# A change to a kernel

A Trainium2 kernel in Tile for eight cores. Each change is traced through the code before it is run; then its result is given, and at the end why.

## The inputs

From the reference program:

~~~python
kernel_name = 'mk_macaron_d2_jaxref_r8_16af80'
~~~

The reference program's inputs, by name, type and shape, before any split over the cores:

~~~text
L0_attn_x: bfloat16 [4, 1024, 128]
L0_attn_Wqkv: bfloat16 [384, 128]
L0_attn_Wout: bfloat16 [128, 128]
L0_attn_bout: bfloat16 [128]
L0_ffn_router_w: bfloat16 [8, 128]
L0_ffn_expert_bias: bfloat16 [8]
L0_ffn_w1: bfloat16 [8, 256, 128]
L0_ffn_w3: bfloat16 [8, 256, 128]
L0_ffn_w2: bfloat16 [8, 128, 256]
L0_ffn_sw1: bfloat16 [2, 256, 128]
L0_ffn_sw3: bfloat16 [2, 256, 128]
L0_ffn_sw2: bfloat16 [2, 128, 256]
L1_attn_in_proj_weight: bfloat16 [3072, 128]
L1_attn_in_proj_bias: bfloat16 [3072]
L1_attn_out_proj_weight: bfloat16 [128, 1024]
L1_attn_out_proj_bias: bfloat16 [128]
L1_ffn_w_gate: bfloat16 [352, 128]
L1_ffn_w_up: bfloat16 [352, 128]
L1_ffn_w_down: bfloat16 [128, 352]
~~~

## The kernel

This version passes the check below.

~~~python
import numpy as np
import ml_dtypes
import concourse.bass as bass
from concourse import mybir
F32 = mybir.dt.float32
BF16 = mybir.dt.bfloat16
F16 = mybir.dt.float16
I32 = mybir.dt.int32
ACT = mybir.ActivationFunctionType
ALU = mybir.AluOpType
AX = mybir.AxisListType
GROUPS = [list(range(8))]
BIG = -1.0e30
STAGE = 99
def input_shard_spec():
    return {}
def kernel(tc, ins, outs):
    nc = tc.nc
    out = outs[0]
    V, S, G, T = nc.vector, nc.scalar, nc.gpsimd, nc.tensor
    bf = ml_dtypes.bfloat16
    ident = np.eye(128, dtype=np.float32)
    mk = np.full((8, 128, 128), BIG, np.float32)
    for r in range(8):
        for R in range(8):
            for ii in range(16):
                for qq in range(16):
                    if ii < qq or (ii == qq and R <= r):
                        mk[r, qq::32, R * 16 + ii] = 0.0
    eye16 = np.zeros((128, 4, 16), np.float32)
    for g in range(4):
        for q in range(16):
            eye16[32 * g + q, :, q] = 1.0
    neg = np.full((128, 128), BIG, np.float32)
    for t in range(128):
        for s in range(128):
            if t % 32 == s % 32:
                neg[t, s] = 0.0
    mneg = np.zeros((128, 2), np.float32)
    for p in range(128):
        c = (p % 32) // 8
        mneg[p, 0] = -1.0 if c % 2 else 0.0
        mneg[p, 1] = -1.0 if c >= 2 else 0.0
    rowsel = np.kron(np.eye(4, dtype=np.float32), np.ones((32, 1), np.float32))
    cb = np.concatenate([ident, neg, eye16.reshape(128, 64), np.tile(ident, (1, 4))], axis=1)
    cb_d = nc.inline_tensor(cb.astype(bf), name="cbf")
    cf = np.concatenate([ident, mneg, np.zeros((128, 2)), np.full((128, 4), -0.5, np.float32),
                         np.tile(-1e-6 * np.arange(8, dtype=np.float32), (128, 1)), np.ones((128, 128)), rowsel], axis=1)
    qmask = np.zeros((32, 8, 128), np.float32)
    for j in range(8):
        for q in range(128):
            if q < 16 * j:
                qmask[16, j, q] = 1.0
            elif q < 16 * j + 16:
                qmask[q - 16 * j, j, q] = 1.0
    qm_d = nc.inline_tensor(qmask.reshape(32, 1024).astype(bf), name="cqm")
    kre_d = nc.dram_tensor("kre_keep", [4, 128, 4096], BF16)
    cf_d = nc.inline_tensor(cf.astype(np.float32), name="cf32")
    mk_d = nc.inline_tensor(mk.astype(bf), name="cmask")
    import contextlib
    with contextlib.ExitStack() as ctx:
        P1 = ctx.enter_context(tc.sbuf_pool(name="one", bufs=1))
        PW = ctx.enter_context(tc.sbuf_pool(name="work", bufs=2))
        PG = ctx.enter_context(tc.sbuf_pool(name="gate", bufs=4))
        PS = ctx.enter_context(tc.psum_pool(name="ps", bufs=1))
        cnt = [0]
        def nm(s):
            cnt[0] += 1
            return f"{s}{cnt[0]}"
        def psA(dt=F32):
            return PS.tile([128, 1024], dt, name=nm("pa"), tag="a", bufs=2)
        def psB(dt=F32):
            return PS.tile([128, 512 if dt == F32 else 1024], dt, name=nm("pb"), tag="b", bufs=2)
        def psC():
            return PS.tile([128, 512], F32, name=nm("pc"), tag="c", bufs=2)
        SHARE = {"kall0": "w1n", "kall1": "w3n", "kall2": "w2n", "qT": "kall3", "kT5": "w1n", "v5": "w3n", "oT": "w2n", "every": "w1n", "of": "vmine0", "x5T": "k40"}
        def one(shape, dt, name):
            return P1.tile(shape, dt, name=name, tag=SHARE.get(name, name))
        pid = nc.sync.partition_id()
        x0 = one([128, 4, 128], BF16, "x0")
        nc.sync.dma_start(
            out=x0[:], in_=ins["L0_attn_x"][:, :, :].rearrange("b (i r) d -> i b r d", r=8)[:, :, bass.ds(pid, 1), :].rearrange("i b r d -> i b (r d)"))
        cbt = one([128, cb.shape[1]], BF16, "cbt")
        cft = one([128, cf.shape[1]], F32, "cft")
        nc.sync.dma_start(out=cbt[:], in_=cb_d[:, :])
        nc.sync.dma_start(out=cft[:], in_=cf_d[:, :])
        idb = cbt[:, 0:128]
        negm = cbt[:, 128:256]
        eye16t = cbt[:, 256:320]
        id4 = cbt[:, 320:832]
        idf = cft[:, 0:128]
        mnegk = cft[:, 128:129]
        mnegq = cft[:, 129:130]
        mhalf = cft[:, 132:136]
        tiebrk = cft[:, 136:144]
        idf_ones = cft[:, 144:145]
        rsel = cft[:, 272:276]
        w1n = one([128, 10, 2, 128], BF16, "w1n")
        w3n = one([128, 10, 2, 128], BF16, "w3n")
        w2n = one([128, 10, 256], BF16, "w2n")
        def ld(t, key, lo, n, pat):
            nc.sync.dma_start(out=t[:, lo:lo + n], in_=ins[key][:, :, :].rearrange(pat, **({"c": 2} if "c" in pat else {})))
        rwn = one([8, 128], BF16, "rwn")
        nc.sync.dma_start(out=rwn[:], in_=ins["L0_ffn_router_w"][:, :])
        ebb = one([128, 8], BF16, "ebb")
        nc.sync.dma_start(out=ebb[:], in_=ins["L0_ffn_expert_bias"][:].unsqueeze(0).broadcast_to([128, 8]))
        for e in range(0, 8, 2):
            nc.sync.dma_start(out=w1n[:, 2 + e:4 + e], in_=ins["L0_ffn_w1"][e:e + 2].rearrange("e (p c) d -> p e c d", c=2))
            nc.sync.dma_start(out=w3n[:, 2 + e:4 + e], in_=ins["L0_ffn_w3"][e:e + 2].rearrange("e (p c) d -> p e c d", c=2))
            nc.sync.dma_start(out=w2n[:, 2 + e:4 + e], in_=ins["L0_ffn_w2"][e:e + 2].rearrange("e d h -> d e h"))
        ld(w1n, "L0_ffn_sw1", 0, 2, "e (p c) d -> p e c d")
        ld(w3n, "L0_ffn_sw3", 0, 2, "e (p c) d -> p e c d")
        ld(w2n, "L0_ffn_sw2", 0, 2, "e d h -> d e h")
        wqkvn = one([128, 3, 128], BF16, "wqkvn")
        nc.sync.dma_start(out=wqkvn[:], in_=ins["L0_attn_Wqkv"][:, :].rearrange("(c p) d -> p c d", p=128))
        won = one([128, 128], BF16, "won")
        nc.sync.dma_start(out=won[:], in_=ins["L0_attn_Wout"][:, :])
        boutb = one([128, 128], BF16, "boutb")
        nc.sync.dma_start(out=boutb[:], in_=ins["L0_attn_bout"][:].unsqueeze(0).broadcast_to([128, 128]))
        mkt = one([128, 128], BF16, "mkt")
        nc.sync.dma_start(out=mkt[:], in_=mk_d[:, :, :][bass.ds(pid, 1), :, :].rearrange("r p k -> p (r k)"))
        wgn = one([128, 3, 128], BF16, "wgn")
        wun = one([128, 3, 128], BF16, "wun")
        for t, k in ((wgn, "L1_ffn_w_gate"), (wun, "L1_ffn_w_up")):
            nc.sync.dma_start(out=t[:, 0:2], in_=ins[k][0:256].rearrange("(c p) d -> p c d", p=128))
            nc.sync.dma_start(out=t[0:96, 2], in_=ins[k][256:352])
        wdn = one([128, 352], BF16, "wdn")
        nc.sync.dma_start(out=wdn[:], in_=ins["L1_ffn_w_down"][:, :])
        wpn = one([128, 24, 128], BF16, "wpn")
        nc.sync.dma_start(out=wpn[:], in_=ins["L1_attn_in_proj_weight"][:, :].rearrange("(c p) d -> p c d", p=128))
        wopn = one([128, 1024], BF16, "wopn")
        nc.sync.dma_start(out=wopn[:], in_=ins["L1_attn_out_proj_weight"][:, :])
        ipb = one([128, 24], BF16, "ipb")
        nc.sync.dma_start(out=ipb[:], in_=ins["L1_attn_in_proj_bias"][:].rearrange("(c p) -> p c", p=128), allow_slow_non_contiguous=True)
        opbb = one([128, 128], BF16, "opbb")
        nc.sync.dma_start(out=opbb[:], in_=ins["L1_attn_out_proj_bias"][:].unsqueeze(0).broadcast_to([128, 128]))
        flip = [0]
        def evac(dst, src):
            flip[0] ^= 1
            if flip[0]:
                V.tensor_copy(dst, src)
            else:
                S.copy(dst, src)
        def ln_b(x, dst, b):
            st = PW.tile([128, 6], F32, name=nm("st"), tag="st", bufs=4)
            mv = PW.tile([128, 2], F32, name=nm("mv"), tag="mv", bufs=4)
            rs = PW.tile([128, 1], F32, name=nm("rs"), tag="rs", bufs=4)
            V.bn_stats(st[:], x[:, b, :])
            V.bn_aggr(mv[:], st[:])
            G.tensor_scalar(mv[:, 1:2], mv[:, 1:2], 1e-5, None, ALU.add)
            G.tensor_tensor(rs[:], mv[:, 1:2], mhalf[:, 0:1], ALU.pow)
            V.tensor_scalar(dst, x[:, b, :], mv[:, 0:1], rs[:], ALU.subtract, ALU.mult)
            return rs
        def ln_t(x, b, preload=None):
            xn = PW.tile([128, 128], F32, name=nm("xn"), tag="xn", bufs=4)
            rs = ln_b(x, xn[:], b)
            if preload is not None:
                junk = PW.tile([128, 1], F32, name=nm("junk"), tag="junk")
                S.activation(junk[:], rs[:], preload, scale=0.0)
            pt = psB()
            T.transpose(pt[:, 0:128], xn[:], idf)
            return pt
        xA = one([128, 4, 128], F32, "xA")
        xB = one([128, 4, 128], F32, "xB")
        xC = one([128, 4, 128], F32, "xC")
        G.tensor_copy(xA[:], x0[:])
        w1T = one([128, 10, 2, 128], BF16, "w1T")
        w3T = one([128, 10, 2, 128], BF16, "w3T")
        w2T = one([128, 10, 2, 128], BF16, "w2T")
        def prep_expert(e):
            pt = psB(BF16)
            for c in range(2):
                T.transpose(pt[:, c * 128:(c + 1) * 128], w1n[:, e, c, :], idb)
                T.transpose(pt[:, 256 + c * 128:384 + c * 128], w3n[:, e, c, :], idb)
                T.transpose(pt[:, 512 + c * 128:640 + c * 128], w2n[:, e, c::2], idb)
            evac(w1T[:, e].rearrange("p a b -> p (a b)"), pt[:, 0:256])
            evac(w3T[:, e].rearrange("p a b -> p (a b)"), pt[:, 256:512])
            evac(w2T[:, e].rearrange("p a b -> p (a b)"), pt[:, 512:768])
        rT = one([128, 8], BF16, "rT")
        ebias = one([128, 8], F32, "ebias")
        lnst = {}
        def ln_1(x, b):
            st = PW.tile([128, 6], F32, name=nm("st"), tag="st", bufs=4)
            mv = PW.tile([128, 2], F32, name=nm("mv"), tag="mv", bufs=4)
            rs = PW.tile([128, 1], F32, name=nm("rs"), tag="rs", bufs=4)
            V.bn_stats(st[:], x[:, b, :])
            V.bn_aggr(mv[:], st[:])
            G.tensor_scalar(mv[:, 1:2], mv[:, 1:2], 1e-5, None, ALU.add)
            G.tensor_tensor(rs[:], mv[:, 1:2], mhalf[:, 0:1], ALU.pow)
            lnst[b] = (mv, rs)
        def ln_2(x, b, pool):
            mv, rs = lnst[b]
            xn = PW.tile([128, 128], F32, name=nm("xn"), tag="xn", bufs=4)
            V.tensor_scalar(xn[:], x[:, b, :], mv[:, 0:1], rs[:], ALU.subtract, ALU.mult)
            lnst[b] = xn
            if pool is not None:
                ln_t2(b, pool)
        def ln_t2(b, pool):
            xn = lnst[b]
            pt = lnst[b] = pool()
            T.transpose(pt[:, 0:128], xn[:], idf)
        def ln_3(xh, xl, b):
            pt = lnst[b]
            S.copy(xh, pt[:, 0:128])
            V.tensor_tensor(xl, pt[:, 0:128], xh, ALU.subtract)
        def xhl():
            xh = PW.tile([128, 512], BF16, name=nm("xh"), tag="xh", bufs=1)
            xl = PW.tile([128, 512], BF16, name=nm("xl"), tag="xl", bufs=1)
            return xh, xl
        def ffn0(x, xo, first, pre=None):
            xh, xl = pre or xhl()
            for b in range(0 if pre is None else 4, 4):
                bs = slice(b * 128, (b + 1) * 128)
                pt = ln_t(x0 if first else x, b)
                S.copy(xh[:, bs], pt[:, 0:128])
                V.tensor_tensor(xl[:, bs], pt[:, 0:128], xh[:, bs], ALU.subtract)
            yacc = PW.tile([128, 4, 128], F32, name=nm("yacc"), tag="yacc", bufs=1)
            G.tensor_copy(yacc[:], x[:])
            cw = PW.tile([128, 4, 8], F32, name=nm("cw"), tag="cw")
            def router():
                if first:
                    ptr = psB(BF16)
                    T.transpose(ptr[:, 0:8], rwn[:], idb[0:8, 0:8])
                    V.tensor_copy(rT[:], ptr[:, 0:8])
                    V.tensor_tensor(ebias[:], ebb[:], tiebrk, ALU.add)
                pl = psB()
                for b in range(4):
                    for k, xx in enumerate((xh, xl)):
                        T.matmul(pl[:, b * 8:(b + 1) * 8], lhsT=xx[:, b * 128:(b + 1) * 128], rhs=rT[:],
                                 start=(b == 0 and k == 0), stop=(k == 1), skip_group_check=True)
                lg = PW.tile([128, 4, 8], F32, name=nm("lg"), tag="lg")
                V.tensor_tensor(lg[:], pl[:, 0:32].rearrange("p (b e) -> p b e", e=8), ebias[:].unsqueeze(1).broadcast_to([128, 4, 8]), ALU.add)
                m8 = PW.tile([128, 4, 8], F32, name=nm("m8"), tag="m8")
                for b in range(4):
                    V.max(m8[:, b, :], lg[:, b, :])
                dd = PW.tile([128, 4], F32, name=nm("dd"), tag="dd")
                V.tensor_tensor(dd[:], m8[:, :, 0], m8[:, :, 1], ALU.subtract)
                th = PW.tile([128, 4], F32, name=nm("th"), tag="th")
                S.activation(th[:], dd[:], ACT.Tanh, scale=0.5)
                w2nd = PW.tile([128, 4], F32, name=nm("w2nd"), tag="w2nd")
                G.tensor_scalar(th[:], th[:], 0.5, None, ALU.mult)
                G.tensor_scalar(w2nd[:], th[:], -0.5, 0.25, ALU.mult, ALU.add)
                is1 = PW.tile([128, 4, 8], F32, name=nm("is1"), tag="is1")
                V.tensor_tensor(is1[:], lg[:], m8[:, :, 0:1].broadcast_to([128, 4, 8]), ALU.is_ge)
                V.tensor_tensor(cw[:], lg[:], m8[:, :, 1:2].broadcast_to([128, 4, 8]), ALU.is_ge)
                G.tensor_tensor(cw[:], cw[:], w2nd[:].unsqueeze(2).broadcast_to([128, 4, 8]), ALU.mult)
                G.tensor_tensor(is1[:], is1[:], th[:].unsqueeze(2).broadcast_to([128, 4, 8]), ALU.mult)
                G.tensor_tensor(cw[:], cw[:], is1[:], ALU.add)
            pend = []
            state = {}
            def flush():
                e, c, gh, gl, bl = pend.pop(0)
                st0 = e != 1 and c == 0
                if st0:
                    state["acc"] = psC()
                acc = state["acc"]
                for k, gg in enumerate((gh, gl)):
                    for n, b in enumerate(bl):
                        T.matmul(acc[:, n * 128:(n + 1) * 128], lhsT=gg[:, n * 128:(n + 1) * 128], rhs=w2T[:, e, c, :],
                                 start=(st0 and k == 0 and n == 0), stop=(e != 0 and c == 1 and k == 1), skip_group_check=True)
                if c == 1 and e != 0:
                    for n, b in enumerate(bl):
                        an = acc[:, n * 128:(n + 1) * 128]
                        if e == 1:
                            V.scalar_tensor_tensor(xo[:, b], an, 0.5, yacc[:, b], ALU.mult, ALU.add)
                        else:
                            V.scalar_tensor_tensor(yacc[:, b], an, cw[:, b, e - 2:e - 1], yacc[:, b], ALU.mult, ALU.add)
            chunks = [(e, c, (0, 1, 2, 3)) for e in range(2, 10) for c in range(2)]
            chunks += [(e, c, bl) for bl in ((0, 1), (2, 3)) for e in range(2) for c in range(2)]
            for idx, (e, c, bl) in enumerate(chunks):
                if first and c == 0 and bl[0] == 0:
                    prep_expert(e)
                if pre is not None and idx in (2, 5, 8):
                    fp4_quant((2, 5, 8).index(idx))
                if pre is not None and idx in (13, 15, 17):
                    fp4_tr((13, 15, 17).index(idx))
                n = 128 * len(bl)
                cs = slice(bl[0] * 128, bl[0] * 128 + n)
                if idx % 3 == 2 and not first:
                    h1, h3 = psB()[:, 0:n], psB()[:, 0:n]
                else:
                    ph = psA()
                    h1, h3 = ph[:, 0:n], ph[:, 512:512 + n]
                for hh, wt in ((h1, w1T), (h3, w3T)):
                    T.matmul(hh, lhsT=wt[:, e, c, :], rhs=xh[:, cs], start=True, stop=False)
                    T.matmul(hh, lhsT=wt[:, e, c, :], rhs=xl[:, cs], start=False, stop=True)
                sl = PG.tile([128, n], F32, name=nm("sl"), tag="sl", bufs=4)
                S.activation(sl[:], h1, ACT.Silu)
                gt = PG.tile([128, n], F32, name=nm("gt"), tag="gt", bufs=3)
                V.tensor_tensor(gt[:], sl[:], h3, ALU.mult)
                gh = PG.tile([128, n], BF16, name=nm("gh"), tag="gh")
                S.copy(gh[:], gt[:])
                gl = PG.tile([128, n], BF16, name=nm("gl"), tag="gl")
                (V if e < 2 else G).tensor_tensor(gl[:], gt[:], gh[:], ALU.subtract)
                if idx == 1:
                    router()
                pend.append((e, c, gh, gl, bl))
                if len(pend) > 2:
                    flush()
            while pend:
                flush()
        def quant(src, dst, F, parts=128, meng=V, meng2=V):
            nb = F // 16
            b3 = lambda a: a.rearrange("p (n k) -> p n k", k=16)
            mx = PW.tile([128, 22], F32, name=nm("mx"), tag="mx", bufs=4)
            sc = PW.tile([128, 22], F32, name=nm("sc"), tag="sc", bufs=4)
            iv = PW.tile([128, 22], F32, name=nm("iv"), tag="iv", bufs=4)
            n = PW.tile([128, 352], F32, name=nm("qn"), tag="qn", bufs=3)
            m = PW.tile([128, 352], F32, name=nm("qm"), tag="qm", bufs=3)
            pp = slice(0, parts)
            V.tensor_reduce(mx[pp, 0:nb], b3(src), AX.X, ALU.max, apply_absolute_value=True)
            V.tensor_scalar(sc[pp, 0:nb], mx[pp, 0:nb], float(np.float32((1 + 2.0 ** -22) / 6.0)), 1e-12, ALU.mult, ALU.max)
            V.reciprocal(iv[pp, 0:nb], sc[pp, 0:nb])
            V.tensor_tensor(b3(n[pp, 0:F]), b3(src), iv[pp, 0:nb].unsqueeze(2).broadcast_to([parts, nb, 16]), ALU.mult)
            V.tensor_scalar(m[pp, 0:F].bitcast(I32), n[pp, 0:F].bitcast(I32), 0x7F800000, None, ALU.bitwise_and)
            meng.tensor_scalar(m[pp, 0:F], m[pp, 0:F], 1.0, 1.5 * 2.0 ** 22, ALU.max, ALU.mult)
            meng2.tensor_tensor(n[pp, 0:F], n[pp, 0:F], m[pp, 0:F], ALU.add)
            V.tensor_tensor(n[pp, 0:F], n[pp, 0:F], m[pp, 0:F], ALU.subtract)
            meng.tensor_tensor(b3(dst), b3(n[pp, 0:F]), sc[pp, 0:nb].unsqueeze(2).broadcast_to([parts, nb, 16]), ALU.mult)
        wqkvT = one([128, 3, 128], BF16, "wqkvT")
        wx4 = one([128, 2, 4, 128], BF16, "wx4")
        woT = one([128, 128], BF16, "woT")
        vmine = [one([128, 274], BF16, f"vmine{b}") for b in range(4)]
        k4 = [one([128, 4, 128], BF16, f"k4{b}") for b in range(4)]
        q4 = [one([128, 4, 128], BF16, f"q4{b}") for b in range(4)]
        zer = one([128, 128], BF16, "zer")
        def prep_attn():
            for b in range(4):
                G.memset(vmine[b][:], 1.0)
            G.memset(zer[:], 0.0)
            pt = psB(BF16)
            for c in range(3):
                T.transpose(pt[:, c * 128:(c + 1) * 128], wqkvn[:, c, :], idb)
            T.transpose(pt[:, 384:512], won[:], idb)
            V.tensor_copy(wqkvT[:].rearrange("p a b -> p (a b)"), pt[:, 0:384])
            V.tensor_copy(woT[:], pt[:, 384:512])
            for w in range(2):
                for s in range(4):
                    G.tensor_copy(wx4[:, w, s, :].rearrange("p (t c d) -> p t c d", t=4, c=4),
                                  wqkvT[:, w, s * 32:(s + 1) * 32].rearrange("p (t d) -> p t d", t=4).unsqueeze(2).broadcast_to([128, 4, 4, 8]))
        wgT = one([128, 352], F32, "wgT")
        wuT = one([128, 352], F32, "wuT")
        wdT = one([128, 3, 128], F32, "wdT")
        CH = [(0, 128), (128, 128), (256, 96)]
        wpT = one([128, 24, 128], BF16, "wpT")
        wopT = one([128, 8, 128], BF16, "wopT")
        obiasb = one([128, 128], F32, "obiasb")
        cap1 = one([128, 128], BF16, "cap1")
        idh = one([128, 128], F16, "idh")
        qb = one([128, 8], F32, "qb")
        wqs = {}
        def fp4_quant(i):
            wq = wqs[i] = PW.tile([128, 3, 128], F32, name=nm("wq"), tag=f"wq{i}", bufs=1)
            if i < 2:
                t = (wgn, wun)[i]
                quant(t[:, 0:2].rearrange("p a b -> p (a b)"), wq[:, 0:2].rearrange("p a b -> p (a b)"), 256)
                quant(t[0:96, 2], wq[0:96, 2], 128, 96)
            else:
                quant(wdn[:], wq[:].rearrange("p a b -> p (a b)")[:, 0:352], 352)
        def fp4_tr(i):
            wq = wqs[i]
            pt = psB()
            if i < 2:
                for c, (o, n) in enumerate(CH):
                    T.transpose(pt[:, o:o + n], wq[0:n, c, :], idf[0:n, 0:n])
                S.copy((wgT, wuT)[i][:], pt[:, 0:352])
            else:
                for c, (o, n) in enumerate(CH):
                    T.transpose(pt[0:n, c * 128:(c + 1) * 128], wq[:].rearrange("p a b -> p (a b)")[:, o:o + n], idf)
                    S.copy(wdT[0:n, c], pt[0:n, c * 128:(c + 1) * 128])
        def prep_l1():
            for c in range(0, 24, 8):
                pt = psB(BF16)
                for k in range(8):
                    T.transpose(pt[:, k * 128:(k + 1) * 128], wpn[:, c + k, :], idb)
                evac(wpT[:, c:c + 8].rearrange("p a b -> p (a b)"), pt[:])
            pt = psB(BF16)
            for k in range(8):
                T.transpose(pt[:, k * 128:(k + 1) * 128], wopn[:, k * 128:(k + 1) * 128], idb)
            evac(wopT[:].rearrange("p a b -> p (a b)"), pt[:])
            bvb = PW.tile([128, 8, 128], BF16, name=nm("bvb"), tag="kre", bufs=2)
            G.tensor_copy(bvb[:], ipb[:, 16:24].unsqueeze(2).broadcast_to([128, 8, 128]))
            pb = psB()
            for c in range(8):
                T.matmul(pb[:, 0:128], lhsT=bvb[:, c, :], rhs=wopT[:, c, :], start=(c == 0), stop=(c == 7))
            V.tensor_tensor(obiasb[:], opbb[:], pb[:, 0:128], ALU.add)
            G.tensor_scalar(cap1[:], negm, 80.0, -30000.0, ALU.add, ALU.max)
            G.tensor_copy(idh[:], idb)
            V.tensor_copy(qb[:], ipb[:, 0:8])
        ffn0(xA, xB, True)
        prep_attn()
        kall = [one([128, 8, 4, 128], BF16, f"kall{b}") for b in range(4)]
        vall = [one([128, 8, 274], BF16, f"vall{b}") for b in range(4)]
        vh = [v[:, :, 0:272].rearrange("p j (h c) -> p j h c", c=17) for v in vall]
        qmaxs = one([128, 4], F32, "qmaxs")
        scal = one([128, 4], F32, "scal")
        def proj4(pq, which, dst, mg, xh, xl):
            for s in range(4):
                T.matmul(pq[:, s * 128:(s + 1) * 128], lhsT=wx4[:, which, s, :], rhs=xh[:], start=(s == 0), stop=False, skip_group_check=True)
                T.matmul(pq[:, s * 128:(s + 1) * 128], lhsT=wx4[:, which, s, :], rhs=xl[:], start=False, stop=True, skip_group_check=True)
            hi = PG.tile([128, 512], BF16, name=nm("hi"), tag="gh")
            S.copy(hi[:], pq)
            V.scalar_tensor_tensor(dst[:].rearrange("p s i -> p (s i)"), hi[:], mg, pq, ALU.mult, ALU.add)
        qx, qpsum, qn2, qpn, incs = {}, {}, {}, {}, {}
        def qkv_a(b):
            xh = PW.tile([128, 128], BF16, name=nm("xhb"), tag="xhb", bufs=4)
            xl = PW.tile([128, 128], BF16, name=nm("xlb"), tag="xlb", bufs=4)
            ln_3(xh[:], xl[:], b)
            qx[b] = (xh, xl)
        def qkv_b(cc, b):
            xh, xl = qx[b]
            pq = qpsum[b] = psA()
            proj4(pq[:, 0:512], 1, k4[b], mnegk, xh, xl)
            i1 = cc.remote_dma_broadcast_einops(kall[b][:].rearrange("p r s i -> p r (s i)"), k4[b][:].rearrange("p s i -> p (s i)"),
                                                remote_sem=cc.sems[2 * b], repeat="R p f -> S p R f")
            incs[2 * b] = i1
        def qkv_v(cc, b):
            xh, xl = qx[b]
            pv = psB()
            wf = wqkvT[:].rearrange("p a b -> p (a b)")
            T.matmul(pv[:, 0:384], lhsT=xh[:], rhs=wf, start=True, stop=False)
            T.matmul(pv[:, 0:384], lhsT=xl[:], rhs=wf, start=False, stop=True)
            vm = vmine[b][:, 0:272].rearrange("p (h c) -> p h c", c=17)
            pvv = pv[:, 256:384].rearrange("p (h d) -> p h d", d=8)
            sq = PG.tile([128, 256], F32, name=nm("sq"), tag="gl")
            S.activation(sq[:], pv[:, 0:256], ACT.Square)
            S.copy(vm[:, :, 0:8], pvv)
            nr = PW.tile([128, 32], F32, name=nm("nr"), tag="nr")
            V.tensor_reduce(nr[:], sq[:].rearrange("p (n d) -> p n d", d=8), AX.X, ALU.add)
            V.tensor_reduce(vmine[b][:, 272:273], nr[:, 16:32], AX.X, ALU.max)
            V.tensor_tensor(vm[:, :, 8:16], pvv, vm[:, :, 0:8], ALU.subtract)
            i2 = cc.remote_dma_broadcast_einops(vall[b][:], vmine[b][:],
                                                remote_sem=cc.sems[2 * b + 1], repeat="R (j i) f -> S (R i) j f", sizes={"i": 16})
            incs[2 * b + 1] = i2
            qn = qn2[b] = PW.tile([128, 1], F32, name=nm("qn2"), tag="qn2")
            V.tensor_reduce(qn[:], nr[:, 0:16], AX.X, ALU.max)
        def qkv_c(b):
            proj4(qpsum[b][:, 512:1024], 0, q4[b], mnegq, *qx[b])
        def qkv_d(b):
            pn = qpn[b] = psB()
            T.matmul(pn[0:1, 0:128], lhsT=qn2[b][:], rhs=idf, start=True, stop=True, skip_group_check=True)
            qm = qn2[b] = PW.tile([1, 1], F32, name=nm("qmx"), tag="qmx")
            V.tensor_reduce(qm[:], pn[0:1, 0:128], AX.X, ALU.max)
            V.tensor_scalar(qm[:], qm[:], 1e-10, None, ALU.max)
        def qkv_e(b):
            T.matmul(qpn[b][:, 300:301], lhsT=cft[0:1, 144:272], rhs=qn2[b][:], start=True, stop=True, skip_group_check=True)
            V.tensor_copy(qmaxs[:, b:b + 1], qpn[b][:, 300:301])
        UNITS = [(0,), (1, 7), (2, 6), (3, 5), (4,)]
        dall = one([128, 132], F32, "dall")
        SC0 = float(np.float32(8 ** -0.5))
        def tail_a(b):
            ot, st = ots_[b], tst[b]
            tr = PW.tile([128, 4, 4, 32], F32, name=nm("tr"), tag="ots")
            V.transpose(tr[:].rearrange("p t b c -> p (t b c)"), ot[:])
            st["tr"] = tr
        def tail_b(b):
            st = tst[b]
            tr = st["tr"]
            rr = dall[:, b * 16:(b + 1) * 16].rearrange("p (t b) -> p t b", t=4)
            V.reciprocal(rr, tr[:, :, :, 16])
            on = PW.tile([128, 4, 4, 8], F32, name=nm("on"), tag="on")
            onv = on[:].rearrange("p b t d -> p t b d")
            V.tensor_tensor(onv, tr[:, :, :, 0:8], tr[:, :, :, 8:16], ALU.add)
            V.tensor_tensor(onv, onv, rr.unsqueeze(3).broadcast_to([128, 4, 4, 8]), ALU.mult)
            oT0 = PW.tile([128, 128], F32, name=nm("oT0"), tag="oT0", bufs=1)
            V.transpose(oT0[:], on[:].rearrange("p b t d -> p (b t d)"))
            oh = st["oh"] = PW.tile([128, 128], BF16, name=nm("oh"), tag="oh")
            ol = st["ol"] = PW.tile([128, 128], BF16, name=nm("ol"), tag="ol")
            V.tensor_copy(oh[:], oT0[:])
            V.tensor_tensor(ol[:], oT0[:], oh[:], ALU.subtract)
        def tail_d(b):
            st = tst[b]
            pw = psB()
            T.matmul(pw[:, 0:128], lhsT=st["oh"][:], rhs=woT[:], start=True, stop=False)
            T.matmul(pw[:, 0:128], lhsT=st["ol"][:], rhs=woT[:], start=False, stop=True)
            V.tensor_tensor(xA[:, b, :], xB[:, b, :], pw[:, 0:128], ALU.add)
        def s_part(b, u, half, kre):
            sp = psA()
            for qd in range(2):
                t = half * 2 + qd
                col = qd * 512
                tl = slice(32 * t, 32 * t + 32)
                for ji, j in enumerate(u):
                    w = 128 - 16 * j
                    for s in range(4):
                        T.matmul(sp[:, col + s * w:col + (s + 1) * w], lhsT=kre[tl, s, j].rearrange("p r i -> p (r i)"),
                                 rhs=q4[b][tl, s, 16 * j:128], start=(s == 0 and ji == 0), stop=False, skip_group_check=True)
                    o = sp[:, col:col + 4 * w].rearrange("p (a w) -> p a w", a=4)
                    T.matmul(o[:, :, 0:16], lhsT=mkt[32 * t:32 * t + 16, :], rhs=eye16t[32 * t:32 * t + 16, :].rearrange("p (a w) -> p a w", a=4),
                             start=False, stop=True, skip_group_check=True)
                    col += 4 * w
            return sp
        def e_part(b, u, half, sp, eng):
            wtot = sum(128 - 16 * j for j in u)
            pe = PG.tile([128, 2, 512], F32, name=nm("pe"), tag="pe", bufs=4)
            S.activation(pe[:, :, 0:4 * wtot], sp[:].rearrange("p (q c) -> p q c", q=2)[:, :, 0:4 * wtot], ACT.Exp, scale=scal[:, b:b + 1])
            ph = pe[:].rearrange("p q c -> p (q c)").bitcast(BF16)[:, 1::2].rearrange("p (q c) -> p q c", q=2)
            pl = PG.tile([128, 2, 512], BF16, name=nm("pl"), tag="sl", bufs=4)
            eng.tensor_tensor(pl[:, :, 0:4 * wtot], pe[:, :, 0:4 * wtot], ph[:, :, 0:4 * wtot], ALU.subtract)
            return ph, pl
        def pv_part(b, ot, u, half, pp):
            for qd in range(2):
                t = half * 2 + qd
                col = 0
                for j in u:
                    w = 128 - 16 * j
                    for s in range(4):
                        T.matmul(ot[32 * s:32 * s + 17, t * 128 + 16 * j:(t + 1) * 128],
                                 lhsT=vh[b][:, j, 4 * s + t, :], rhs=pp[:, qd, col + s * w:col + (s + 1) * w],
                                 start=False, stop=False, skip_group_check=True)
                    col += 4 * w
        steps = [(b, ui, half) for b in range(4) for ui in range(5) for half in range(2)]
        LOLAG = 3
        kres, ots_, tst = {}, {}, {b: {} for b in range(4)}
        P = {}
        def prep_scale(b):
            km = PW.tile([128, 1], F32, name=nm("km"), tag="km")
            V.tensor_reduce(km[:], vall[b][:, :, 272], AX.X, ALU.max)
            V.scalar_tensor_tensor(km[:], km[:], 1e-10, qmaxs[:, b:b + 1], ALU.max, ALU.mult)
            V.reciprocal(km[:], km[:])
            V.tensor_scalar(scal[:, b:b + 1], km[:], float(51200.0 * 8 ** -0.5), SC0, ALU.mult, ALU.min)
            G.tensor_scalar(dall[:, 128 + b:129 + b], scal[:, b:b + 1], SC0, None, ALU.is_ge)
        def prep_kre(b, ss=(0, 1, 2, 3)):
            if ss[0] == 0:
                kres[b] = PW.tile([128, 4, 8, 8, 16], BF16, name=nm("kre"), tag="kre")
            kre = kres[b]
            for s in ss:
                src = kall[b][:, :, s, :].rearrange("p r (j i) -> p j r i", i=16)
                (G if s == 1 else V).tensor_copy(kre[:, s], src)
            if ss[-1] == 3:
                nc.sync.dma_start(out=kre_d[b, :, :], in_=kre[:].rearrange("p s j r i -> p (s j r i)"))
        ones_t = []
        def onesb():
            return ones_t[-1][:]
        def row_max1(g, hf, qT, kT5):
            gs = slice(g * 128, (g + 1) * 128)
            sp = psA()
            for par in range(2):
                for cc4 in range(4):
                    c = hf * 4 + cc4
                    T.matmul(sp[:, par * 512 + cc4 * 128:par * 512 + (cc4 + 1) * 128],
                             lhsT=qT[64 * par:64 * par + 64, c, gs], rhs=kT5[64 * par:64 * par + 64, c, gs],
                             start=(cc4 == 0), stop=True, skip_group_check=True)
            for par in range(2):
                T.matmul(sp[:, par * 512:(par + 1) * 512], lhsT=negm, rhs=id4, start=False, stop=True, skip_group_check=True)
            mx = PW.tile([128, 8], F32, name=nm("smx"), tag="rr")
            V.tensor_reduce(mx[:], sp[:].rearrange("p (h k) -> p h k", k=128), AX.X, ALU.max)
            V.tensor_scalar(mx[:], mx[:], -1.0, None, ALU.mult)
            dg = PW.tile([128, 2, 4, 128], BF16, name=nm("dg"), tag="ots")
            for h in range(8):
                V.tensor_scalar(dg[:, h // 4, h % 4, :], idb, mx[:, h:h + 1], None, ALU.mult)
            return dg
        def split_diag(mx):
            f = PW.tile([128, 128], F32, name=nm("dgf"), tag="xn", bufs=4)
            hi = PW.tile([128, 128], BF16, name=nm("dgh"), tag="xlb", bufs=4)
            lo = PW.tile([128, 128], BF16, name=nm("dgl"), tag="xlb", bufs=4)
            V.tensor_scalar(f[:], idf, mx[:], None, ALU.mult)
            V.tensor_copy(hi[:], f[:])
            V.tensor_tensor(lo[:], f[:], hi[:], ALU.subtract)
            return hi, lo
        def attn0_safe():
            qmt = PW.tile([32, 8, 128], BF16, name=nm("qmt"), tag="ots")
            nc.sync.dma_start(out=qmt[:].rearrange("p j q -> p (j q)"), in_=qm_d[:, :])
            kmt = PW.tile([32, 128], BF16, name=nm("kmt"), tag="kmt", bufs=1)
            G.memset(kmt[:], BIG)
            V.tensor_copy(kmt[0:16], mkt[0:16, :])
            for b in range(4):
                kre = PW.tile([128, 4, 8, 8, 16], BF16, name=nm("kre"), tag="kre")
                nc.sync.dma_start(out=kre[:].rearrange("p s j r i -> p (s j r i)"), in_=kre_d[b, :, :])
                ot = psC()
                T.matmul(ot[:], lhsT=zer[:], rhs=id4, start=True, stop=False, skip_group_check=True)
                for s in range(4):
                    for t in range(4):
                        qz = PW.tile([128, 128], BF16, name=nm("qzs"), tag="xhb", bufs=4)
                        V.tensor_scalar(qz[:], q4[b][:, s, :], rsel[:, t:t + 1], None, ALU.mult)
                        sp = psA()
                        for hb in range(2):
                            T.matmul(sp[:, hb * 512:(hb + 1) * 512], lhsT=qz[:], rhs=kre[:, s, 4 * hb:4 * hb + 4].rearrange("p j r i -> p (j r i)"),
                                     start=True, stop=False, skip_group_check=True)
                        for j in range(8):
                            T.matmul(sp[:, j * 128:(j + 1) * 128], lhsT=qmt[:, j, :], rhs=kmt[:], start=False, stop=True, skip_group_check=True)
                        mx = PW.tile([128, 1], F32, name=nm("smx"), tag="rr")
                        V.tensor_reduce(mx[:], sp[:], AX.X, ALU.max)
                        V.tensor_scalar(mx[:], mx[:], -1.0, None, ALU.mult)
                        dgs = split_diag(mx)
                        sq = psA()
                        offs = {}
                        for j in range(8):
                            w = 128 - 16 * j
                            offs[j] = (j // 4) * 512 + sum(128 - 16 * jj for jj in range(4 * (j // 4), j))
                            o = sq[:, offs[j]:offs[j] + w]
                            T.matmul(o, lhsT=kre[:, s, j].rearrange("p r i -> p (r i)"), rhs=qz[:, 16 * j:128], start=(j % 4 == 0), stop=False, skip_group_check=True)
                            T.matmul(o[:, 0:16], lhsT=mkt[0:16, :], rhs=eye16t[0:16, 0:16], start=False, stop=False, skip_group_check=True)
                            for dg in dgs:
                                T.matmul(o, lhsT=onesb(), rhs=dg[:, 16 * j:128], start=False, stop=True, skip_group_check=True)
                        pe = PG.tile([128, 2, 512], F32, name=nm("pe"), tag="pe", bufs=4)
                        pl = PG.tile([128, 2, 512], BF16, name=nm("pl"), tag="sl", bufs=4)
                        ph = pe[:].rearrange("p q c -> p (q c)").bitcast(BF16)[:, 1::2].rearrange("p (q c) -> p q c", q=2)
                        for hb, n in ((0, 416), (1, 160)):
                            S.activation(pe[:, hb, 0:n], sq[:, hb * 512:hb * 512 + n], ACT.Exp, scale=float(8 ** -0.5))
                            V.tensor_tensor(pl[:, hb, 0:n], pe[:, hb, 0:n], ph[:, hb, 0:n], ALU.subtract)
                        for pp in (ph, pl):
                            for j in range(8):
                                w = 128 - 16 * j
                                o = offs[j] % 512
                                T.matmul(ot[32 * s:32 * s + 17, t * 128 + 16 * j:(t + 1) * 128], lhsT=vh[b][:, j, 4 * s + t, :],
                                         rhs=pp[:, j // 4, o:o + w], start=False, stop=False, skip_group_check=True)
                ots_[b] = ot
                tail_a(b)
                tail_b(b)
                tail_d(b)
        def good_rows():
            cl = PW.tile([128, 132], F32, name=nm("cl"), tag="cl", bufs=1)
            G.tensor_scalar(cl[:], dall[:], 1e-25, 1e25, ALU.max, ALU.min)
            ok = PW.tile([128, 132], F32, name=nm("ok"), tag="ok", bufs=1)
            V.tensor_tensor(ok[:], cl[:], dall[:], ALU.is_equal)
            oks = PW.tile([128, 1], F32, name=nm("oks"), tag="oks")
            V.tensor_reduce(oks[:], ok[:], AX.X, ALU.add)
            pn = psB()
            T.matmul(pn[0:1, 0:1], lhsT=oks[:], rhs=idf_ones, start=True, stop=True)
            oki = PW.tile([1, 1], I32, name=nm("oki"), tag="oki")
            V.tensor_copy(oki[:], pn[0:1, 0:1])
            return nc.values_load(oki[0:1, 0:1], min_val=0, max_val=16896)
        def with_ones():
            o = PW.tile([128, 128], BF16, name=nm("ones"), tag="onesb", bufs=1)
            G.memset(o[:], 1.0)
            ones_t.append(o)
        def attn0(cc):
            ET = mybir.EngineType
            pre = xhl()
            ev = {}
            def at(k, fn, *a):
                ev.setdefault(k, []).append((fn, a))
            def got(b):
                cc.wait_inc(cc.sems[2 * b], incs[2 * b], acquire=[kall[b][:]])
                cc.wait_inc(cc.sems[2 * b + 1], incs[2 * b + 1], acquire=[vall[b][:]])
            def addb():
                G.tensor_tensor(xB[:], xB[:], boutb[:].unsqueeze(1).broadcast_to([128, 4, 128]), ALU.add)
            at(1, qkv_d, 1)
            at(4, qkv_e, 1)
            at(3, addb)
            for b, k in ((2, 1), (3, 5)):
                at(k, qkv_b, cc, b)
                at(k + 1, qkv_v, cc, b)
                at(k + 1, qkv_c, b)
                at(k + 2, got, b)
                at(k + 3, qkv_d, b)
                at(k + 7, qkv_e, b)
            for b in range(4):
                if b:
                    for i in range(3):
                        at(10 * b - 8 + i, prep_kre, b, ((0, 1), (2,), (3,))[i])
                    at(10 * b - 5, prep_scale, b)
                z = 10 * b + 9 + LOLAG
                at(z + 2, tail_a, b)
                at(z + 3, tail_b, b)
                at(z + 6, tail_d, b)
                at(z + 7, ln_1, xA, b)
                at(z + 9, ln_2, xA, b, None)
                at(z + 11, ln_t2, b, psB)
                at(z + 12, lambda b: ln_3(pre[0][:, b * 128:(b + 1) * 128], pre[1][:, b * 128:(b + 1) * 128], b), b)
            with tc.manual_schedule(engines={ET.PE, ET.Activation, ET.DVE, ET.Pool}):
                ln_1(xB, 0)
                ln_1(xB, 1)
                junk = PW.tile([128, 1], F32, name=nm("junk"), tag="junk")
                S.activation(junk[:], lnst[0][1][:], ACT.Exp, scale=0.0)
                ln_2(xB, 0, psC)
                ln_1(xB, 2)
                ln_2(xB, 1, psC)
                ln_1(xB, 3)
                qkv_a(0)
                qkv_b(cc, 0)
                qkv_a(1)
                ln_2(xB, 2, psC)
                ln_2(xB, 3, psC)
                qkv_v(cc, 0)
                qkv_b(cc, 1)
                qkv_v(cc, 1)
                qkv_a(2)
                qkv_a(3)
                qkv_c(0)
                qkv_d(0)
                qkv_c(1)
                qkv_e(0)
                got(0)
                got(1)
                prep_kre(0)
                prep_scale(0)
                for k in range(len(steps) + LOLAG + 14):
                    if k < len(steps):
                        b, ui, half = steps[k]
                        sp = s_part(b, UNITS[ui], half, kres[b])
                        P[k] = e_part(b, UNITS[ui], half, sp, G if (ui, half) in ((0, 1), (2, 0), (3, 1)) else V)
                        if (ui, half) == (0, 0):
                            ot = ots_[b] = psC()
                            T.matmul(ot[:], lhsT=zer[:], rhs=id4, start=True, stop=False, skip_group_check=True)
                    for fn, a in ev.get(k, []):
                        fn(*a)
                    if 0 <= k - 1 < len(steps):
                        b, ui, half = steps[k - 1]
                        pv_part(b, ots_[b], UNITS[ui], half, P[k - 1][0])
                    kl = k - LOLAG
                    if 0 <= kl < len(steps):
                        b, ui, half = steps[kl]
                        pv_part(b, ots_[b], UNITS[ui], half, P[kl][1])
                    if k == len(steps):
                        junk = PW.tile([128, 1], F32, name=nm("junk"), tag="junk")
                        S.activation(junk[:], mhalf[:, 0:1], ACT.Silu)
            return pre
        def ffn1(x, xo):
            xqTs = []
            for b in range(4):
                xn = PW.tile([128, 128], F32, name=nm("xn"), tag="xn", bufs=4)
                ln_b(x, xn[:], b)
                xq = PW.tile([128, 128], F32, name=nm("xq"), tag="xq", bufs=2)
                quant(xn[:], xq[:], 128, meng=V if b == 0 else G)
                pt = psB()
                T.transpose(pt[:, 0:128], xq[:], idf)
                xqT = PW.tile([128, 128], F32, name=nm("xqT"), tag="xqT", bufs=4)
                S.copy(xqT[:], pt[:, 0:128])
                xqTs.append(xqT)
            for b in range(4):
                ph = psA()
                T.matmul(ph[:, 0:352], lhsT=xqTs[b][:], rhs=wgT[:], start=True, stop=True)
                T.matmul(ph[:, 512:864], lhsT=xqTs[b][:], rhs=wuT[:], start=True, stop=True)
                sl = PG.tile([128, 352], F32, name=nm("s1"), tag="sl", bufs=4)
                S.activation(sl[:], ph[:, 0:352], ACT.Silu)
                h = PG.tile([128, 352], F32, name=nm("h"), tag="gt", bufs=3)
                V.tensor_tensor(h[:], sl[:], ph[:, 512:864], ALU.mult)
                hq = PG.tile([128, 352], F32, name=nm("hq"), tag="pe", bufs=4)
                quant(h[:], hq[:], 352, meng=G if b < 3 else V, meng2=G if b < 2 else V)
                pt = psB()
                hT = PW.tile([128, 3, 128], F32, name=nm("hT"), tag="hT")
                for c, (o, n) in enumerate(CH):
                    T.transpose(pt[0:n, c * 128:(c + 1) * 128], hq[:, o:o + n], idf)
                S.copy(hT[:, 0:2].rearrange("p a b -> p (a b)"), pt[:, 0:256])
                S.copy(hT[0:96, 2], pt[0:96, 256:384])
                acc = psC()
                for c, (o, n) in enumerate(CH):
                    T.matmul(acc[:, 0:128], lhsT=hT[0:n, c, :], rhs=wdT[0:n, c, :], start=(c == 0), stop=(c == 2))
                V.scalar_tensor_tensor(xo[:, b], acc[:, 0:128], 0.5, x[:, b], ALU.mult, ALU.add)
        x5T = one([128, 4, 4, 32], F16, "x5T")
        qT = one([128, 8, 512], F16, "qT")
        kT5 = one([128, 8, 512], F16, "kT5")
        v5 = one([128, 4, 16, 65], F16, "v5")
        oT = one([128, 8, 4, 128], F16, "oT")
        def l1_attention(safe):
            for s in range(4):
                pt = ln_t(xA, s, ACT.Exp if s == 3 else None)
                S.copy(x5T[:, :, s, :], pt[:, 0:128].rearrange("p (g q) -> p g q", g=4))
            G.tensor_tensor(xC[:], xA[:], obiasb[:].unsqueeze(1).broadcast_to([128, 4, 128]), ALU.add)
            x5f = x5T[:].rearrange("p g s q -> p (g s q)")
            G.memset(v5[:, :, :, 64:65], 1.0)
            for c in range(8):
                pq = psA()
                T.matmul(pq[:, 0:512], lhsT=wpT[:, c, :], rhs=x5f, start=True, stop=True)
                T.matmul(pq[:, 512:1024], lhsT=wpT[:, 8 + c, :], rhs=x5f, start=True, stop=True)
                V.tensor_scalar(qT[:, c, :], pq[:, 0:512], qb[:, c:c + 1], 0.125, ALU.add, ALU.mult)
                S.copy(kT5[:, c, :], pq[:, 512:1024])
            for g in range(4):
                pv = psA()
                for k in range(2):
                    T.matmul(pv[:, k * 512:(k + 1) * 512], lhsT=x5f[:, g * 128:(g + 1) * 128],
                             rhs=wpT[:, 16 + 4 * k:20 + 4 * k].rearrange("p a b -> p (a b)"), start=True, stop=True)
                V.tensor_copy(v5[:, g, 0:8, 0:64], pv[:, 0:512].rearrange("p (h d) -> p h d", d=64))
                S.copy(v5[:, g, 8:16, 0:64], pv[:, 512:1024].rearrange("p (h d) -> p h d", d=64))
            for g in range(4):
                gs = slice(g * 128, (g + 1) * 128)
                pes = []
                for hf in range(2):
                    dg = row_max1(g, hf, qT, kT5) if safe else None
                    sp = psA()
                    for cc4 in range(4):
                        c = hf * 4 + cc4
                        for par in range(2):
                            T.matmul(sp[:, par * 512 + cc4 * 128:par * 512 + (cc4 + 1) * 128],
                                     lhsT=kT5[64 * par:64 * par + 64, c, gs], rhs=qT[64 * par:64 * par + 64, c, gs],
                                     start=(cc4 == 0), stop=True, skip_group_check=True)
                    if safe:
                        for par in range(2):
                            T.matmul(sp[:, par * 512:(par + 1) * 512], lhsT=negm, rhs=id4, start=False, stop=False, skip_group_check=True)
                            T.matmul(sp[:, par * 512:(par + 1) * 512], lhsT=onesb(), rhs=dg[:, par].rearrange("p c q -> p (c q)"), start=False, stop=True, skip_group_check=True)
                    sm = PG.tile([128, 8, 128], F32, name=nm("sm"), tag="pe", bufs=4)
                    V.scalar_tensor_tensor(sm[:], sp[:].rearrange("p (h q) -> p h q", q=128), -80.0, cap1[:].unsqueeze(1).broadcast_to([128, 8, 128]), ALU.max, ALU.min)
                    pe = PG.tile([128, 2, 4, 128], BF16, name=nm("pe"), tag="sl", bufs=4)
                    S.activation(pe[:].rearrange("p a b c -> p (a b c)"), sm[:].rearrange("p h q -> p (h q)"), ACT.Exp)
                    pes.append(pe)
                rr = dall[:, 64 + g * 16:80 + g * 16]
                on = PW.tile([128, 16, 64], F16, name=nm("on5"), tag="ots")
                for h0, hn, pool in ((0, 7, psC), (7, 7, psC), (14, 2, psB)):
                    po = pool()
                    for k in range(hn):
                        hh = h0 + k
                        T.matmul(po[:, k * 65:(k + 1) * 65], lhsT=pes[hh // 8][:, hh % 2, (hh // 2) % 4, :], rhs=v5[:, g, hh, :],
                                 start=(k == 0), stop=True, skip_group_check=True)
                    pov = po[:, 0:hn * 65].rearrange("p (h d) -> p h d", d=65)
                    V.reciprocal(rr[:, h0:h0 + hn], pov[:, :, 64])
                    V.tensor_tensor(on[:, h0:h0 + hn], pov[:, :, 0:64], rr[:, h0:h0 + hn].unsqueeze(2).broadcast_to([128, hn, 64]), ALU.mult)
                pt = psB(F16)
                for c in range(8):
                    T.transpose(pt[:, c * 128:(c + 1) * 128], on[:, 2 * c:2 * c + 2].rearrange("p a b -> p (a b)"), idh[:])
                for hf in range(2):
                    S.copy(oT[:, 4 * hf:4 * hf + 4, :, g * 32:(g + 1) * 32], pt[:, hf * 512:(hf + 1) * 512].rearrange("p (c s q) -> p c s q", c=4, s=4))
            junk = PW.tile([128, 1], F32, name=nm("junk"), tag="junk")
            S.activation(junk[:], dall[:, 127:128], ACT.Silu, scale=0.0)
            for s in range(4):
                pf = psC()
                for c in range(8):
                    T.matmul(pf[:, 0:128], lhsT=oT[:, c, s, :], rhs=wopT[:, c, :], start=(c == 0), stop=(c == 7))
                V.tensor_tensor(xC[:, s], xC[:, s], pf[:, 0:128], ALU.add)
        with tc.collective(replica_groups=GROUPS, shared_outs=[t[:] for t in kall + vall], sems=8) as cc:
            pre = attn0(cc)
        ffn0(xA, xC, False, pre)
        ffn1(xC, xA)
        prep_l1()
        fin = one([128, 4, 128], BF16, "fin")
        l1_attention(False)
        good = good_rows()
        ffn1(xC, fin)
        with tc.If(good < 16896, preferred_fallthrough_block=False):
            with_ones()
            attn0_safe()
            ffn0(xA, xC, False)
            ffn1(xC, xA)
            l1_attention(True)
            ffn1(xC, fin)
        every = one([128, 4, 8, 128], BF16, "every")
        with tc.collective(replica_groups=GROUPS, shared_outs=[every[:]], sems=1) as cc:
            inc = cc.remote_dma_broadcast_einops(every[:], fin[:], remote_sem=cc.sems[0], repeat="R p b f -> S p b R f")
            cc.wait_inc(cc.sems[0], inc, acquire=[every[:]])
        nc.sync.dma_start(out=out[:, :, :].rearrange("b (i r) d -> i b (r d)", r=8), in_=every[:].rearrange("p b r d -> p b (r d)"))
~~~

## The check

Each version is built for the chip and then run in the instruction-level simulator with its race detector on. The run must end, and the outputs must be finite and agree with the reference within bounds. A version can fail by a data race, a semaphore race, a deadlock, NaN or inf, wrong values, a read of memory that it has not written, or a refusal by the build. The simulator fills memory that was never written with NaN and refuses most reads of bytes that still belong to an earlier tile. Tile gives a tile its slot at its first write; tiles of one tag take their slots in the order in which the code first writes them, while other ready work may be reordered; a deadlock over slots is found when the kernel is built. The race detector takes semaphore waits and drains, with what follows from them, as order. Queue order serves between TensorE's matmuls and transposes, except in the row-tile case below; on another engine it does not order a compute instruction's write after an earlier compute instruction's read, whatever the distance. It also counts as data races, when nothing orders them, two engines on one PSUM bank and 32-partition quadrant, reads included; two matmuls from different row tiles of one tiling mode into one bank and quadrant; and two Pool instructions in which different Q7 cores both read or both write the same 16 partitions, the cores being counted from each operand's start partition. A wait on an engine's compute instruction covers its earlier compute instructions. Most reads of SBUF or PSUM bytes last written under another tensor's name are refused, padding included.

## Change 1, to the kernel above

~~~diff
--- before.py
+++ after.py
@@ -437,14 +437,15 @@
         def qkv_c(b):
             proj4(qpsum[b][:, 512:1024], 0, q4[b], mnegq, *qx[b])
         def qkv_d(b):
-            pn = qpn[b] = psB()
+            pn = psB()
             T.matmul(pn[0:1, 0:128], lhsT=qn2[b][:], rhs=idf, start=True, stop=True, skip_group_check=True)
             qm = qn2[b] = PW.tile([1, 1], F32, name=nm("qmx"), tag="qmx")
             V.tensor_reduce(qm[:], pn[0:1, 0:128], AX.X, ALU.max)
             V.tensor_scalar(qm[:], qm[:], 1e-10, None, ALU.max)
         def qkv_e(b):
-            T.matmul(qpn[b][:, 300:301], lhsT=cft[0:1, 144:272], rhs=qn2[b][:], start=True, stop=True, skip_group_check=True)
-            V.tensor_copy(qmaxs[:, b:b + 1], qpn[b][:, 300:301])
+            pn = psB()
+            T.matmul(pn[:, 0:1], lhsT=cft[0:1, 144:272], rhs=qn2[b][:], start=True, stop=True, skip_group_check=True)
+            V.tensor_copy(qmaxs[:, b:b + 1], pn[:, 0:1])
         UNITS = [(0,), (1, 7), (2, 6), (3, 5), (4,)]
         dall = one([128, 132], F32, "dall")
         SC0 = float(np.float32(8 ** -0.5))
@@ -634,6 +635,9 @@
             def got(b):
                 cc.wait_inc(cc.sems[2 * b], incs[2 * b], acquire=[kall[b][:]])
                 cc.wait_inc(cc.sems[2 * b + 1], incs[2 * b + 1], acquire=[vall[b][:]])
+            def new_ot(b):
+                ot = ots_[b] = psC()
+                V.memset(ot[:], 0.0)
             def addb():
                 G.tensor_tensor(xB[:], xB[:], boutb[:].unsqueeze(1).broadcast_to([128, 4, 128]), ALU.add)
             at(1, qkv_d, 1)
@@ -686,14 +690,17 @@
                 got(1)
                 prep_kre(0)
                 prep_scale(0)
+                warm = psB()
                 for k in range(len(steps) + LOLAG + 14):
                     if k < len(steps):
                         b, ui, half = steps[k]
                         sp = s_part(b, UNITS[ui], half, kres[b])
                         P[k] = e_part(b, UNITS[ui], half, sp, G if (ui, half) in ((0, 1), (2, 0), (3, 1)) else V)
                         if (ui, half) == (0, 0):
-                            ot = ots_[b] = psC()
-                            T.matmul(ot[:], lhsT=zer[:], rhs=id4, start=True, stop=False, skip_group_check=True)
+                            if b == 0:
+                                new_ot(0)
+                            at(k + 6, new_ot, b + 1) if b < 3 else None
+                        T.matmul(warm[:], lhsT=zer[:], rhs=id4, start=True, stop=True, skip_group_check=True)
                     for fn, a in ev.get(k, []):
                         fn(*a)
                     if 0 <= k - 1 < len(steps):
~~~

### Trace

1. Hunks in order.
   - `qkv_d`/`qkv_e`: the single tile `qpn[b]`, shared by the row maximum (partition 0, columns 0:128) and the broadcast (column 300), becomes two `psB()` tiles. The broadcast moves to column 0. Tag "b", two slots of one bank.
   - `new_ot(b)`: new helper with a `psC()` tile and `V.memset(ot[:], 0.0)`. Tag "c", two slots of one bank.
   - Main loop: `warm = psB()` is written by a zero matmul on each of the 40 steps. The first-matmul zeroing of `ot` goes. `new_ot(0)` runs at k=0, and `new_ot(b + 1)` is put on `ev[10b + 6]` for b = 0, 1, 2.

2. `qkv_d`/`qkv_e` data. `T.matmul(pn[:, 0:1], lhsT=cft[0:1, 144:272], rhs=qn2[b][:]...)` has K=1, M=128, N=1 and `start=True`, so all 128 partitions of column 0 are written before `V.tensor_copy(qmaxs[:, b:b + 1], pn[:, 0:1])`. Columns 144:272 of `cf` hold ones (128+2+2+4+8 = 144). `qn2[b]` is the [1,1] `qm` left by `qkv_d`. Nothing still reads `qpn`. The values are the same as before.

3. Does a long-lived `warm` starve tag "b"? Its first write is at k=0 after `s_part` and its last at k=39, so one of two slots is held all that time. Every other "b" tile of the loop must then live one at a time in the other slot.
   - k=1: `qkv_d(1)`, freed by its `tensor_reduce`.
   - k=2: `qkv_v(2)`, freed by its last reader, the subtraction into `vm[:, :, 8:16]`.
   - k=4: `qkv_e(1)` then `qkv_d(2)`, in list order, as `at(4, qkv_e, 1)` is registered first.
   - k=6: `qkv_v(3)`.
   - k=8: `qkv_e(2)`, then `qkv_d(3)`.
   - k=12: `qkv_e(3)`.
   - k=18, 28, 38: `tail_d`, freed by its add.
   - k=23, 33: `ln_t2`, held until `ln_3` at 24, 34.

4. The held intervals need care: is another "b" tile first written between `ln_t2` at k=23 and `ln_3` at k=24? `ev[23]` holds `prep_kre(3, ...)`, and `ev[24]` holds `tail_a(1)` (z = 22, z+2 = 24) and another `prep_kre` part; none takes tag "b". k=33/34 is the same with only `tail_a(2)`. k=43 and 53 come after `warm` has been released. With the old long `qpn` (k=4 to 8) `qkv_v(3)` at 6 would have found no slot; the split removes exactly that.

5. Could the held slot still block by rotation? Slots come from a free pool at first write, so a tile takes whichever is free. Every release needed is by an instruction earlier in the code, and all four compute engines keep code order in this block, so no wait points forward. `warm` is never read, and its release depends on its PE writes alone.

6. `warm` operands: `zer` [128,128] bf16 was filled by `G.memset(zer[:], 0.0)` in `prep_attn`; `id4` is `cbt[:, 320:832]`, 512 columns. The output is 512 fp32, one bank. Does it meet the row tiles of `s_part`? Those write "a" banks, so no bank is shared. Successive writes of `warm` are full-array TensorE writes in issue order.

7. Now `ot` without a `start=True` matmul. `pv_part` uses `start=False` everywhere. The bank's bits are whatever earlier "c" tiles left: set on some columns, perhaps clear on others. The Trainium skill's PSUM page says that on trn2 a VectorE memset to 0 with no first-flag matmul gives the same sum either way: a set bit adds to 0, a clear bit overwrites the 0. The condition is that no matmul of the group carries the flag, and none into `ot` does.

8. Does the bit granularity (quadrant × column) break it? Each matmul writes `ot[32 * s:32 * s + 17, t * 128 + 16 * j:(t + 1) * 128]`. The first unit, j=0, covers columns t*128 to t*128+128 for t=0,1 in half 0 and t=2,3 in half 1. Later units j=1,7 and so on name subsets of those columns on the same 17 partitions, so they add. Partitions 17 to 31 of each quadrant are named by no matmul and keep the memset's 0, so `V.transpose(..., ot[:])` in `tail_a` reads finite, owned data.

9. Slot and order of `new_ot`. Four earlier "c" tiles from `ln_2(xB, ...)` are read by `qkv_a(0..3)`, all before the loop. At k=0 `ot` 0 takes one slot; at k=6 `ot` 1 takes the other. For b=1, `ot` 2 comes at k=16; `ot` 0 had its last `pv_part` at k=12 (lo part of step 9) and `tail_a(0)` at k=14. For b=2, `ot` 3 comes at k=26 after `tail_a(1)` at k=24. No third live tile appears. `ots_[b+1]` is set before `pv_part` first uses it: `ots_[1]` at 6, use at 11.

10. The riskier point: the memset now writes on DVE a bank that DVE itself read last, and queue order does not order a write after a read. What closes it? Tile tracks that dependence; moreover `tail_b(0)` at k=15 runs `V.reciprocal(rr, tr[:, :, :, 16])`, which needs the transpose of k=14 complete, hence a wait on it before the memset at k=16. For `ot` 0 the last DVE reads are the `ln_3` subtractions of `qkv_a(2)`; `qkv_d(0)` then has `V.tensor_scalar(qm...)` reading what `V.tensor_reduce(qm...)` wrote, a wait covering earlier DVE work. For `ot` 1 the same chain applies. ScalarE's `S.copy` reads are ordered by tile release.

11. Memset against PE: `pv_part` at k=1, 11, 21, 31 writes the bytes the memset wrote, so Tile puts a wait between them, and no other engine touches that bank meanwhile. Memset in PSUM is fp32 on VectorE, which is legal.

12. `attn0_safe` keeps its own `start=True` zeroing and is untouched. `new_ot(b + 1)` is appended to `ev` before its step is reached, and `b < 3` stops it at b=2.

13. Weighing: the riskiest new access is the start-less accumulation into memset `ot`, closed by `V.memset(ot[:], 0.0)` over the whole bank and by j=0 covering all columns first. The second risk is one "b" slot for everything else, closed by the separate `pn` in `qkv_e`. The forecast is a pass.

Verdict before the run: it passes the check (chance of passing: 86 in 100).

### Result

The version passed the check.

## Why change 1 passed

A near version deadlocked:

~~~text
concourse.bass_interp.DeadlockException: Deadlock detected!
Tile v5_936 (needed by I-4275, InstMemset from kernel.py::759) is waiting for a slot of tag 'w3n' of pool 'one' (bufs=1); all of that tag's slots are held by kall1_923.
Tile pb238_1191 (needed by I-1192, InstMatmult from kernel.py::421) is waiting for a slot of tag 'b' of pool 'ps' (bufs=2); all of that tag's slots are held by pb223_1104, pb231_1139.
If the tiles on a line above must be live at the same time, raise bufs= for their tag or give some of them another tag.
Core 0, ins I-1193, InstMatmult from kernel.py::422 deadlocked waiting for instruction I-1192, InstMatmult from kernel.py::421 to start in instruction I-1193
[cut]
~~~

From that version to this one:

~~~diff
--- before.py
+++ after.py
@@ -438,5 +438,5 @@
             proj4(qpsum[b][:, 512:1024], 0, q4[b], mnegq, *qx[b])
         def qkv_d(b):
-            pn = qpn[b] = psB()
+            pn = psB()
             T.matmul(pn[0:1, 0:128], lhsT=qn2[b][:], rhs=idf, start=True, stop=True, skip_group_check=True)
             qm = qn2[b] = PW.tile([1, 1], F32, name=nm("qmx"), tag="qmx")
@@ -444,6 +444,7 @@
             V.tensor_scalar(qm[:], qm[:], 1e-10, None, ALU.max)
         def qkv_e(b):
-            T.matmul(qpn[b][:, 300:301], lhsT=cft[0:1, 144:272], rhs=qn2[b][:], start=True, stop=True, skip_group_check=True)
-            V.tensor_copy(qmaxs[:, b:b + 1], qpn[b][:, 300:301])
+            pn = psB()
+            T.matmul(pn[:, 0:1], lhsT=cft[0:1, 144:272], rhs=qn2[b][:], start=True, stop=True, skip_group_check=True)
+            V.tensor_copy(qmaxs[:, b:b + 1], pn[:, 0:1])
         UNITS = [(0,), (1, 7), (2, 6), (3, 5), (4,)]
         dall = one([128, 132], F32, "dall")
~~~

The tightest place is tag 'b', which has two slots. `warm = psB()` is first written at k=0 and last at k=39, so one slot is gone for those 40 of the loop's 57 trips and every other 'b' tile in them must fit in the other. What keeps that right is `qkv_e` taking its own `pn = psB()`. The tile of `qkv_d` is then released after its `tensor_reduce`, and `qkv_v(2)` at k=2 finds a slot.

The near version kept `pn = qpn[b] = psB()` alive until `qkv_e`, for b=1 from k=1 to k=4. Counting `nm` calls from `pb223` as `warm` gives `pb231` for `qkv_d(1)` at k=1 and `pb238` for the first 'b' tile of k=2, `qkv_v(2)`. These are the message's two holders and its waiter. `qkv_e(1)` stands after the blocked matmul in the PE's kept order, so nothing can free a slot. The `v5_936` line likely only follows from that.

The rule comes from the message: a tile needs a free slot of its tag, and both were held.

The memset of `ot` is sound by the Trainium skill's PSUM page: on trn2, a VectorE zero with no `first_mm` matmul in the group gives the right sum. `new_ot` supplies the zero, and `pv_part` uses `start=False` throughout.

The trace in hindsight. The forecast was right. Steps 3 and 4 decided it: one free 'b' slot, with the tiles living one at a time. One step is partly false. Step 4 says of `qkv_v(3)` at k=6 "the split removes exactly that". The k=6 block is real on paper, but the first one stands at k=2, where `warm` and the tile of `qkv_d(1)` (k=1 to 4) block `qkv_v(2)`; the message names that one. The k=6 block was not run. The other numbers recount correctly: `new_ot` at k=6, 16, 26; `tail_a` at 14, 24, 34; `tail_d` at 18, 28, 38; `ln_t2` at 23, 33. The pass settles the checker's view of the DVE write-after-read doubt in step 10; a chip was not run.

To carry over. When a change adds a PSUM tile that lives through a whole loop, list every other tile of that tag with its first write and last read per trip, and check that they fit in the remaining slots. Start from the earliest trip.
